# A change to a kernel

A Trainium2 kernel in Tile for eight cores. Each change is traced through the code before it is run; then its result is given, and at the end why.

## The inputs

From the reference program:

~~~python
kernel_name = 'mk_seq_postln_d1_jaxref_r2_bc0283'
_drawn_inputs = setup_float32
def setup_float32(seed: int=0):
    np.random.seed(seed)
    _w = jnp.asarray
    def _L0_attn_setup():
        import jax, jax.numpy as jnp
        import numpy as np
        import math
        HIDDEN = 512
        N_HEADS = 16
        HEAD = HIDDEN // N_HEADS
        key = jax.random.key(0)
        k1, k2, k3 = jax.random.split(key, 3)
        encodings = jax.random.normal(k1, (2, 1024, HIDDEN), dtype=jnp.float32)
        W_attn = jax.random.normal(k2, (HIDDEN, 3 * HIDDEN), dtype=jnp.float32) * 0.02
        b_attn = jnp.zeros((3 * HIDDEN,), dtype=jnp.float32)
        W_out = jax.random.normal(k3, (HIDDEN, HIDDEN), dtype=jnp.float32) * 0.02
        b_out = jnp.zeros((HIDDEN,), dtype=jnp.float32)
        return {'encodings': encodings, 'W_attn': W_attn, 'b_attn': b_attn, 'W_out': W_out, 'b_out': b_out}
    _L0_attn_in = _L0_attn_setup()
    def _L0_ffn_setup():
        import jax, jax.numpy as jnp
        import numpy as np
        CAPACITY_FACTOR = 0.5
        key = jax.random.key(0)
        ks = jax.random.split(key, 5)
        B, S, D, F = (4, 2048, 512, 2048)
        scale_in = 1.0 / np.sqrt(D)
        scale_ff = 1.0 / np.sqrt(F)
        return {'hidden_states': jax.random.normal(ks[0], (B, S, D), dtype=jnp.float32), 'w_router': jax.random.normal(ks[1], (D,), dtype=jnp.float32) * scale_in, 'W1': jax.random.normal(ks[2], (D, F), dtype=jnp.float32) * scale_in, 'b1': jnp.zeros((F,), dtype=jnp.float32), 'W2': jax.random.normal(ks[3], (F, D), dtype=jnp.float32) * scale_ff, 'b2': jnp.zeros((D,), dtype=jnp.float32)}
    _L0_ffn_in = _L0_ffn_setup()
    _d = {'L0_attn_encodings': _L0_attn_in['encodings'], 'L0_attn_W_attn': _L0_attn_in['W_attn'], 'L0_attn_b_attn': _L0_attn_in['b_attn'], 'L0_attn_W_out': _L0_attn_in['W_out'], 'L0_attn_b_out': _L0_attn_in['b_out'], 'L0_ffn_w_router': _L0_ffn_in['w_router'], 'L0_ffn_W1': _L0_ffn_in['W1'], 'L0_ffn_b1': _L0_ffn_in['b1'], 'L0_ffn_W2': _L0_ffn_in['W2'], 'L0_ffn_b2': _L0_ffn_in['b2']}
    _x0 = _d['L0_attn_encodings']
    _d['L0_attn_encodings'] = jax.random.normal(jax.random.fold_in(jax.random.key(0), 1), (8, 1024, 512), dtype=_x0.dtype)
    del _x0
    return _d
def setup_float32(seed=0):
    import zlib
    import numpy as np
    out = dict(_drawn_inputs(seed))
    spreads = {'L0_attn_b_attn': (0.0, 0.1),
     'L0_attn_b_out': (0.0, 0.1),
     'L0_ffn_b1': (0.0, 0.513),
     'L0_ffn_b2': (0.0, 0.358)}
    factors = {'L0_attn_W_attn': 2.955}
    for name, (base, spread) in spreads.items():
        noise = np.random.default_rng([zlib.crc32(name.encode()), seed]).standard_normal(out[name].shape)
        drawn = base * np.exp(spread * noise) if base else spread * noise
        out[name] = jnp.asarray(drawn.astype(out[name].dtype))
    for name, factor in factors.items():
        out[name] = (out[name] * factor).astype(out[name].dtype)
    return out
def setup_inputs():
    return {k: jnp.asarray(v).astype(jnp.bfloat16) for k, v in setup_float32(0).items()}
~~~

## The kernel

This version passes the check below.

~~~python
import math
from collections import deque
from contextlib import ExitStack
from concourse import bass, mybir
from concourse.libnrt import CoreAddress, get_dma_mask_from_physical, logical_to_physical_core_id
BF = mybir.dt.bfloat16
F32 = mybir.dt.float32
F16 = mybir.dt.float16
I32 = mybir.dt.int32
U32 = mybir.dt.uint32
AF = mybir.ActivationFunctionType
ALU = mybir.AluOpType
AX = mybir.AxisListType
ENG = mybir.EngineType
P = 128
B, S, D, F = 8, 1024, 512, 2048
H, HD = 16, 32
KD = D // P
NT = S // P
CW = 256
NCH = S // CW
FT = F // P
KSEL = S // 2
NW = KSEL // P
NE = 6
SURE = KSEL - (NT - NE) * P
EPS = 1e-5
WIN = {1: [(0, 64), (64, 192), (192, 320), (320, 448)], 2: [(448, 576), (576, 704)],
       3: [(704, 832), (832, 960), (960, 1024)]}
XR = D + 4
def input_shard_spec():
    return {"L0_attn_encodings": (("core_a", "core_b", "hbm"), None, None)}
def route(arm):
    r = arm.logical % 8
    root = logical_to_physical_core_id(arm.logical - r, arm.node_id_4)
    to = CoreAddress.from_physical(root)
    return r, dict(pid=to.pnc, routing_id=to.rid,
                   dma_engine_mask=get_dma_mask_from_physical(arm.pa.phys, root))
def arrivals(arm):
    root = logical_to_physical_core_id(arm.logical, arm.node_id_4)
    return sum(get_dma_mask_from_physical(
        logical_to_physical_core_id(arm.logical + r, arm.node_id_4), root).bit_count() for r in range(1, 8))
def kernel(tc, ins, outs):
    nc = tc.nc
    x = ins["L0_attn_encodings"]
    wa, ba = ins["L0_attn_W_attn"], ins["L0_attn_b_attn"]
    wo, bo = ins["L0_attn_W_out"], ins["L0_attn_b_out"]
    wr = ins["L0_ffn_w_router"]
    w1, b1 = ins["L0_ffn_W1"], ins["L0_ffn_b1"]
    w2, b2 = ins["L0_ffn_W2"], ins["L0_ffn_b2"]
    out = outs[0]
    groups = [list(range(8))]
    fin = {w: nc.dram_tensor(f"fin{w}", [S, D], BF) for w in WIN}
    x1d = nc.dram_tensor("x1d", [S, D], BF)
    es = ExitStack()
    cst = es.enter_context(tc.sbuf_pool(name="cst", bufs=1))
    wrk = es.enter_context(tc.sbuf_pool(name="wrk", bufs=2))
    psS = es.enter_context(tc.psum_pool(name="psS", bufs=3))
    psA = es.enter_context(tc.psum_pool(name="psA", bufs=1))
    psF = es.enter_context(tc.psum_pool(name="psF", bufs=1))
    es_att = ExitStack()
    att = es_att.enter_context(tc.sbuf_pool(name="att", bufs=1))
    es_ep = ExitStack()
    ep = es_ep.enter_context(tc.sbuf_pool(name="ep", bufs=12))
    def sc(name, shape, dt):
        return cst.tile(shape, dt, name=name)
    def sa(name, shape, dt):
        return att.tile(shape, dt, name=name)
    xn = sa("xn", [P, NT, D], BF)
    xT = sa("xT", [P, KD, S], BF)
    Wa = sa("Wa", [P, KD, 3 * D], BF)
    x1b = sc("x1b", [P, NT, D], BF)
    Wo = sc("Wo", [P, KD, D], BF)
    W1 = sc("W1", [P, KD, F], BF)
    W2 = sc("W2", [P, FT, D], BF)
    QK = sa("QK", [P, 2, KD, S], BF)
    V = sa("V", [P, NT, H, HD + 1], BF)
    xv = x[0].rearrange("(t p) d -> p t d", p=P)
    wav = wa[:, :].rearrange("(k p) n -> p k n", p=P)
    brow = sc("brow", [32, P], BF)
    warm = sc("warm", [P, 512], BF)
    nc.vector.memset(warm[:], 0.0)
    def load_wa(n0):
        nc.sync.dma_start(out=Wa[:, :, n0:n0 + CW], in_=wav[:, :, n0:n0 + CW])
    nc.sync.dma_start(out=xn[:, 0:2, :], in_=xv[:, 0:2, :])
    load_wa(0)
    load_wa(D)
    nc.scalar.dma_start(out=brow[0:12, :], in_=ba[:].rearrange("(r c) -> r c", c=P))
    nc.scalar.dma_start(out=brow[12:28, :], in_=b1[:].rearrange("(r c) -> r c", c=P))
    nc.scalar.dma_start(out=brow[28:32, :], in_=wr[:].rearrange("(r c) -> r c", c=P))
    for n0 in (CW, D + CW, 2 * D, 2 * D + CW):
        load_wa(n0)
    nc.sync.dma_start(out=xn[:, 2:4, :], in_=xv[:, 2:4, :])
    nc.sync.dma_start(out=xn[:, 4:8, :], in_=xv[:, 4:8, :])
    nc.sync.dma_start(out=Wo[:], in_=wo[:, :].rearrange("(k p) n -> p k n", p=P))
    wrb = sc("wrb", [P, D], BF)
    nc.sync.dma_start(out=wrb[:], in_=wr[:].partition_broadcast(P))
    bob = sc("bob", [P, D], BF)
    nc.sync.dma_start(out=bob[:], in_=bo[:].partition_broadcast(P))
    b2b = sc("b2b", [P, D], BF)
    nc.sync.dma_start(out=b2b[:], in_=b2[:].partition_broadcast(P))
    nc.sync.dma_start(out=W1[:], in_=w1[:, :].rearrange("(k p) n -> p k n", p=P))
    nc.sync.dma_start(out=W2[:], in_=w2[:, :].rearrange("(k p) n -> p k n", p=P))
    idb = sc("idb", [P, P], BF)
    nc.vector.memset(idb[:], 1.0)
    nc.gpsimd.affine_select(out=idb[:], in_=idb[:], pattern=[[1, P]], compare_op=ALU.is_equal,
                            fill=0.0, base=0, channel_multiplier=-1)
    idf = sc("idf", [P, P], F32)
    nc.vector.tensor_copy(idf[:], idb[:])
    tri = sc("tri", [P, P], BF)
    nc.vector.memset(tri[:], 1.0)
    nc.gpsimd.affine_select(out=tri[:], in_=tri[:], pattern=[[1, P]], compare_op=ALU.is_gt,
                            fill=0.0, base=0, channel_multiplier=-1)
    e0 = sc("e0", [P, P], BF)
    nc.vector.memset(e0[:], 0.0)
    nc.vector.memset(e0[0:1, :], 1.0)
    bhl = sc("bhl", [P, 2, D], BF)
    ones = sc("ones", [P, P], BF)
    nc.vector.memset(ones[:], 1.0)
    nc.vector.memset(V[:, :, :, HD:HD + 1], 1.0)
    iof = wrk.tile([P, KSEL], F32, name="iof", tag="xr")
    nc.gpsimd.iota(iof[:], pattern=[[1, KSEL]], base=0, channel_multiplier=0,
                   allow_small_or_imprecise_dtypes=True)
    ioh = sc("ioh", [P, KSEL], F16)
    nc.vector.tensor_scalar(ioh[:], iof[:], -1024.0, None, ALU.add)
    mhalf = sc("mhalf", [P, 2], F32)
    nc.vector.memset(mhalf[:], -0.5)
    pay = sc("pay", [P, NT, 4], BF)
    pidx = sc("pidx", [P, NT, 2], F32)
    nc.gpsimd.iota(pidx[:, :, 0], pattern=[[1, NT]], base=0, channel_multiplier=0,
                   allow_small_or_imprecise_dtypes=True)
    nc.gpsimd.iota(pidx[:, :, 1], pattern=[[0, NT]], base=0, channel_multiplier=1,
                   allow_small_or_imprecise_dtypes=True)
    nc.vector.tensor_copy(pay[:, :, 0:2], pidx[:])
    nwsum = sc("nwsum", [P, 1], F32)
    cb = sc("cb", [P, 1], F32)
    wow = sc("wow", [P, KD], F32)
    wow3 = sc("wow3", [P, KD, 3], BF)
    bias = sc("bias", [P, D], F32)
    bT = sc("bT", [P, 32], F32)
    bTb = sc("bTb", [P, 32], BF)
    R = sc("R", [P, NT, H], F32)
    s_col = sc("s_col", [P, NT], F32)
    C = sc("C", [P, NT, CW], BF)
    cnt = sc("cnt", [P, NT], F32)
    rank = sc("rank", [P, NT], F32)
    PM = sc("PM", [P, NT, KSEL], BF)
    selc = sc("selc", [P, NT], BF)
    nc.vector.memset(selc[:], 0.0)
    place = sc("place", [P, NT], F16)
    gt = sc("gt", [P, NT], F32)
    info = {}
    for w in range(NW):
        info[w] = (sc(f"gate{w}", [P, 1], F32), sc(f"idx{w}", [P, 1], I32), sc(f"xs{w}", [P, D], BF),
                   sc(f"xsT{w}", [P, KD, P], BF))
    turn = [0, True]
    def bank(shape, dt, name):
        turn[0] ^= 1
        if turn[0] and turn[1]:
            return psA.tile(shape, dt, name=name, tag="a")
        return psF.tile(shape, dt, name=name, tag="f")
    def load_xT(t):
        pt = bank([P, 2, KD, P], BF, "ptx")
        for i in range(2):
            for d in range(KD):
                nc.tensor.transpose(pt[:, i, d, :], xn[:, t + i, d * P:(d + 1) * P], idb[:])
        for i in range(2):
            nc.vector.tensor_copy(xT[:, :, (t + i) * P:(t + i + 1) * P], pt[:, i, :, :])
    def qk_mm(ps, g, c0):
        for which in range(2):
            for d in range(KD):
                nc.tensor.matmul(ps[:, which * CW:(which + 1) * CW],
                                 Wa[:, d, which * D + g * P: which * D + (g + 1) * P],
                                 xT[:, d, c0:c0 + CW], start=(d == 0), stop=(d == KD - 1))
    def qk_out(ps, g, c0):
        nc.vector.tensor_tensor(QK[:, :, g, c0:c0 + CW], ps.rearrange("p (w c) -> p w c", w=2),
                                bT[:, g:g + 5:4].unsqueeze(2).to_broadcast([P, 2, CW]), ALU.add)
    def qk(g, j):
        ps = bank([P, 512], F32, "psqm")
        qk_mm(ps[:], g, j * CW)
        qk_out(ps[:], g, j * CW)
    def v_mm(ps, t):
        for d in range(KD):
            nc.tensor.matmul(ps, xT[:, d, t * P:(t + 1) * P], Wa[:, d, 2 * D:3 * D],
                             start=(d == 0), stop=(d == KD - 1))
    def vproj(t):
        ps = bank([P, 512], F32, "psv")
        v_mm(ps[:], t)
        nc.vector.tensor_copy(V[:, t, :, 0:HD], ps[:].rearrange("p (h e) -> p h e", h=H))
    def qk2(gp, j):
        ps = psS.tile([P, 2, 512], F32, name="psq", tag="s")
        for b in range(2):
            qk_mm(ps[:, b, :], 2 * gp + b, j * CW)
        qk_out(ps[:, 0, :], 2 * gp, j * CW)
        qk_out(ps[:, 1, :], 2 * gp + 1, j * CW)
    def v2(t):
        ps = psS.tile([P, 2, 512], F32, name="psv2", tag="s")
        for b in range(2):
            v_mm(ps[:, b, :], t + b)
        for b in range(2):
            nc.vector.tensor_copy(V[:, t + b, :, 0:HD], ps[:, b, :].rearrange("p (h e) -> p h e", h=H))
    scale = 1.0 / math.sqrt(HD)
    E = {}
    def score_unit(j, g, u):
        c0 = j * CW
        diag = u == j
        st = [psS.tile([P, 2, 512], F32, name=f"ps{a}", tag="s") for a in range(2)]
        for kk in range(2):
            kt = 2 * u + kk
            q0 = P if (diag and kk) else 0
            w = CW - q0
            for h in range(4):
                hs = slice(HD * h, HD * (h + 1))
                nc.tensor.matmul(st[h // 2][:, h % 2, kk * CW: kk * CW + w],
                                 QK[hs, 1, g, kt * P:(kt + 1) * P], QK[hs, 0, g, c0 + q0:c0 + CW],
                                 start=True, stop=True)
        n = 384 if diag else 512
        for a in range(2):
            e = ep.tile([P, 2, 512], BF, name="e", tag="e")
            nc.scalar.activation(e[:, :, 0:n], st[a][:, :, 0:n], AF.Exp, scale=scale)
            if diag:
                m = e[:, :, :].rearrange("p h (b c) -> p h b c", c=CW)[:, :, :, 0:P]
                nc.gpsimd.affine_select(out=m, in_=m, pattern=[[0, 2], [0, 2], [1, P]],
                                        compare_op=ALU.is_ge, fill=0.0, base=0, channel_multiplier=-1)
            E[j, g, u, a] = e
    AV = {}
    def av_group(j, g, part=None):
        us = [j] + list(range(j))
        if part != 1:
            AV[j, g] = bank([P, 2, 4, HD + 1], F32, "av")
        av = AV[j, g]
        todo = [(u, kk, qi, h) for u in us for kk in range(2) for h in range(4) for qi in range(2)
                if not (u == j and kk == 1 and qi == 0)]
        for i, (u, kk, qi, h) in enumerate(todo):
            if part is not None and (part == 1) != (u == us[-1]):
                continue
            off = CW if (u == j and kk == 1) else kk * CW + qi * P
            nc.tensor.matmul(av[:, qi, h, :], E[j, g, u, h // 2][:, h % 2, off:off + P],
                             V[:, 2 * u + kk, 4 * g + h, :], start=(i == 0),
                             stop=(i == len(todo) - 1), skip_group_check=True)
        if part == 0:
            return
        rl = R[:, 2 * j:2 * j + 2, 4 * g:4 * g + 4]
        nc.vector.reciprocal(rl, av[:, :, :, HD])
        nc.vector.tensor_tensor(
            on[j][:, :, g * P:(g + 1) * P].rearrange("p q (h e) -> p q h e", h=4), av[:, :, :, 0:HD],
            rl.unsqueeze(3).to_broadcast([P, 2, 4, HD]), ALU.mult)
    on, OT, rs, mv, sr = {}, {}, {}, {}, {}
    def o_transpose(j, g0=0, g1=KD):
        pt = bank([P, g1 - g0, 2, P], BF, "pto")
        for g in range(g0, g1):
            for qi in range(2):
                nc.tensor.transpose(pt[:, g - g0, qi, :], on[j][:, qi, g * P:(g + 1) * P], idb[:])
        nc.vector.tensor_copy(OT[j][:, g0:g1, :].rearrange("p g c -> p (g c)"),
                              pt[:].rearrange("p g q c -> p (g q c)"))
    xrs = {}
    def resid(j):
        for t in (2 * j, 2 * j + 1):
            xrs[t] = wrk.tile([P, D], F32, name="xr", tag="xr")
            nc.gpsimd.tensor_tensor(xrs[t][:], xn[:, t, :], bias[:], ALU.add)
    def out_proj(j, qi):
        if qi == 0:
            mv[j] = wrk.tile([P, 2, 2], F32, name="mv", tag="mv")
        t = 2 * j + qi
        ps = bank([P, 512], F32, "pso")
        xr = xrs[t]
        for g in range(KD):
            nc.tensor.matmul(ps[:], OT[j][:, g, qi * P:(qi + 1) * P], Wo[:, g, :],
                             start=(g == 0), stop=(g == KD - 1))
        r = wrk.tile([P, D], F32, name="r", tag="r", bufs=4)
        rs[j, qi] = r[:]
        nc.vector.tensor_tensor(r[:], ps[:], xr[:], ALU.add)
        st = wrk.tile([P, 6], F32, name="st", tag="st")
        nc.vector.bn_stats(st[:], r[:])
        nc.vector.bn_aggr(mv[j][:, qi, :], st[:])
    def res_begin(ps, t):
        nc.tensor.matmul(ps, idb[:], xn[:, t, :], start=True, stop=False)
        for i in range(2):
            nc.tensor.matmul(ps, e0[:], bhl[:, i, :], start=False, stop=False)
    def res_end(j, qi, ps):
        for g in range(KD):
            nc.tensor.matmul(ps, OT[j][:, g, qi * P:(qi + 1) * P], Wo[:, g, :],
                             start=False, stop=(g == KD - 1))
        rs[j, qi] = ps
    def res_stats(j):
        mv[j] = wrk.tile([P, 2, 2], F32, name="mv", tag="mv")
        for qi in range(2):
            st = wrk.tile([P, 6], F32, name="st", tag="st")
            nc.vector.bn_stats(st[:], rs[j, qi])
            nc.vector.bn_aggr(mv[j][:, qi, :], st[:])
    def raw_mm(j, ps):
        for qi in range(2):
            t = 2 * j + qi
            for g in range(KD):
                nc.tensor.matmul(ps[:, qi, 0:3], OT[j][:, g, qi * P:(qi + 1) * P], wow3[:, g, :],
                                 start=(g == 0), stop=(g == KD - 1))
            for d in range(KD):
                nc.tensor.matmul(ps[:, qi, 3:4], xT[:, d, t * P:(t + 1) * P], bTb[:, 28 + d:29 + d],
                                 start=(d == 0), stop=(d == KD - 1))
    def raw_out(j, ps):
        sr[j] = wrk.tile([P, 2], F32, name="sr", tag="sr")
        nc.vector.reduce_sum(sr[j][:], ps[:], axis=AX.X)
    def raw_scores(j):
        ps = bank([P, 2, 4], F32, "pss")
        raw_mm(j, ps)
        raw_out(j, ps)
    last = {}
    def last_rows():
        for qi in range(2):
            res_begin(last["r"][:, qi, :], NT - 2 + qi)
        for qi in range(2):
            res_end(NCH - 1, qi, last["r"][:, qi, :])
        raw_mm(NCH - 1, last["s"])
    def keep(t0, t1, src):
        for t in range(t0, t1):
            for w in WIN:
                a, b = max(t * P, WIN[w][0][0]) - t * P, min(t * P + P, WIN[w][-1][1]) - t * P
                if a < b:
                    nc.sync.dma_start(out=fin[w][t * P + a:t * P + b, :], in_=src[a:b, t - t0, :])
    x1r = x1d[:, :].rearrange("(t p) d -> p t d", p=P)
    rstd_, nb_ = {}, {}
    def norm_a(j):
        mean, var = mv[j][:, :, 0], mv[j][:, :, 1]
        t1 = wrk.tile([P, 2], F32, name="t1", tag="t1")
        rstd_[j] = wrk.tile([P, 2], F32, name="rstd", tag="rstd")
        nb_[j] = wrk.tile([P, 2], F32, name="nb", tag="nb")
        nc.vector.tensor_scalar(t1[:], var, EPS, None, ALU.add)
        nc.gpsimd.tensor_tensor(rstd_[j][:], t1[:], mhalf[:], ALU.pow)
        nc.vector.scalar_tensor_tensor(nb_[j][:], mean, nwsum[:], sr[j][:], ALU.mult, ALU.add)
    def norm_s(j):
        nc.vector.scalar_tensor_tensor(s_col[:, 2 * j:2 * j + 2], nb_[j][:], cb[:], rstd_[j][:], ALU.add, ALU.mult)
    def norm_b(j, act):
        mean, var, rstd = mv[j][:, :, 0], mv[j][:, :, 1], rstd_[j]
        a = wrk.tile([P, 2], F32, name="a", tag="a")
        t2 = wrk.tile([P, 2], F32, name="t2", tag="t2")
        nm = wrk.tile([P, 2], F32, name="nm", tag="nm")
        nb1 = wrk.tile([P, 2], F32, name="nb1", tag="nb1")
        nb2 = wrk.tile([P, 2], F32, name="nb2", tag="nb2")
        base = wrk.tile([P, 2, D], BF, name="base", tag="base")
        if act:
            nc.gpsimd.tensor_scalar(nm[:], mean, -1.0, None, ALU.mult)
            nc.gpsimd.tensor_tensor(nb1[:], nm[:], rstd[:], ALU.mult)
            for qi in range(2):
                nc.scalar.activation(x1b[:, 2 * j + qi, :], rs[j, qi], AF.Identity,
                                     bias=nb1[:, qi:qi + 1], scale=rstd[:, qi:qi + 1])
        else:
            for qi in range(2):
                nc.vector.tensor_scalar(x1b[:, 2 * j + qi, :], rs[j, qi], mean[:, qi:qi + 1],
                                        rstd[:, qi:qi + 1], ALU.subtract, ALU.mult)
            nc.gpsimd.tensor_scalar(nm[:], mean, -1.0, None, ALU.mult)
        nc.sync.dma_start(out=x1r[:, 2 * j:2 * j + 2, :], in_=x1b[:, 2 * j:2 * j + 2, :])
        nc.gpsimd.tensor_tensor(t2[:], rstd[:], rstd[:], ALU.mult)
        nc.gpsimd.tensor_tensor(t2[:], t2[:], var, ALU.mult)
        nc.gpsimd.tensor_scalar(t2[:], t2[:], EPS / 4, None, ALU.add)
        nc.gpsimd.tensor_tensor(t2[:], t2[:], mhalf[:], ALU.pow)
        nc.gpsimd.tensor_tensor(a[:], t2[:], rstd[:], ALU.mult)
        nc.gpsimd.tensor_tensor(nb2[:], nm[:], a[:], ALU.mult)
        for qi in range(2):
            if act:
                nc.scalar.activation(base[:, qi, :], rs[j, qi], AF.Identity,
                                     bias=nb2[:, qi:qi + 1], scale=a[:, qi:qi + 1])
            else:
                nc.gpsimd.tensor_scalar(base[:, qi, :], rs[j, qi], a[:, qi:qi + 1], nb2[:, qi:qi + 1],
                                        ALU.mult, ALU.add)
        keep(2 * j, 2 * j + 2, base)
    def compare(j):
        pr = bank([P, 2, P], F32, "psr")
        for qi in range(2):
            nc.tensor.transpose(pr[:, qi, :], s_col[:, 2 * j + qi:2 * j + qi + 1].to_broadcast([P, P]), idf[:])
        if j < NCH - 1:
            s2 = wrk.tile([P, 2, P], F32, name="s2", tag="s2")
            nc.vector.tensor_copy(s2[:], pr[:])
            pr = s2
        prf = pr[:].rearrange("p q c -> p (q c)")
        a, b = 2 * j, 2 * j + 1
        nc.vector.tensor_scalar(C[:, a, P:], pr[:, 1, :], s_col[:, a:a + 1], None, ALU.is_le, ALU.add,
                                accum_out=cnt[:, a:a + 1])
        for i, u in enumerate((a, b)):
            dd = C[:, u, i * P:(i + 1) * P]
            nc.vector.scalar_tensor_tensor(dd, pr[:, i, :], s_col[:, u:u + 1], tri[:], ALU.is_le, ALU.mult)
            nc.vector.scalar_tensor_tensor(dd, pr[:, i, :], s_col[:, u:u + 1], dd, ALU.is_lt, ALU.max)
        for u in range(2 * j):
            nc.vector.tensor_scalar(C[:, u, :], prf, s_col[:, u:u + 1], None, ALU.is_le, ALU.add,
                                    accum_out=cnt[:, u:u + 1])
    def ranks(j):
        a, b = 2 * j, 2 * j + 1
        rp = bank([P, 2], F32, "rp")
        for i in range(2):
            us = [a + k for k in range(i + 1)] + list(range(a))
            for n, u in enumerate(us):
                nc.tensor.matmul(rp[:, i:i + 1], C[:, u, i * P:(i + 1) * P], ones[:, 0:1],
                                 start=(n == 0), stop=(n == len(us) - 1))
        if a:
            nc.vector.scalar_tensor_tensor(rank[:, 0:a], rank[:, 0:a], float(2 * P), cnt[:, 0:a],
                                           ALU.add, ALU.subtract)
        nc.vector.scalar_tensor_tensor(rank[:, a:b], rp[:, 0:1], float(P), cnt[:, a:b], ALU.add, ALU.subtract)
        nc.vector.tensor_copy(rank[:, b:b + 1], rp[:, 1:2])
    def setup_a():
        pb = bank([P, 512], F32, "psb")
        for g in range(KD):
            nc.tensor.matmul(pb[:], bTb[:, 8 + g:9 + g].to_broadcast([P, P]), Wo[:, g, :],
                             start=(g == 0), stop=(g == KD - 1))
        nc.vector.tensor_tensor(bias[:], pb[:], bob[:], ALU.add)
    def setup_b():
        nc.vector.tensor_copy(bhl[:, 0, :], bias[:])
        nc.vector.tensor_tensor(bhl[:, 1, :], bias[:], bhl[:, 0, :], ALU.subtract)
    junk = sc("junk", [P, D], BF)
    def setup_c():
        nc.vector.reduce_sum(nwsum[:], wrb[:], axis=AX.X)
        nc.vector.tensor_scalar(nwsum[:], nwsum[:], -1.0, None, ALU.mult)
        nc.vector.scalar_tensor_tensor(junk[:], bias[:], 1.0, wrb[:], ALU.mult, ALU.mult, accum_out=cb[:])
    def setup_w(g):
        nc.vector.scalar_tensor_tensor(junk[:], Wo[:, g, :], 1.0, wrb[:], ALU.mult, ALU.mult,
                                       accum_out=wow[:, g:g + 1])
    def setup_z():
        for i in range(3):
            nc.vector.tensor_copy(wow3[:, :, i], wow[:])
            if i < 2:
                nc.vector.tensor_tensor(wow[:], wow[:], wow3[:, :, i], ALU.subtract)
    def gates(t0, t1):
        nc.scalar.activation(gt[:, t0:t1], s_col[:, t0:t1], AF.Tanh, scale=0.5)
    def pays(t0, t1):
        g = gt[:, t0:t1]
        nc.vector.tensor_scalar(g, g, 0.25, 0.25, ALU.mult, ALU.add)
        nc.vector.tensor_copy(pay[:, t0:t1, 2], g)
        nc.vector.tensor_tensor(pay[:, t0:t1, 3], g, pay[:, t0:t1, 2], ALU.subtract)
    def places(sel, n):
        pp_ = bank([P, NT], F32, "pp_")
        nc.tensor.matmul(pp_[:, 0:n], tri[:], sel[:, 0:n], start=True, stop=False)
        for t in range(n - 1):
            nc.tensor.matmul(pp_[:, t + 1:n], ones[:], sel[:, t:t + 1].to_broadcast([P, n - 1 - t]),
                             start=False, stop=(t == n - 2))
        nc.vector.scalar_tensor_tensor(place[:, 0:n], sel[:, 0:n], -1024.0, pp_[:, 0:n], ALU.mult, ALU.add)
    def certain():
        nc.vector.tensor_scalar(selr[:, 0:NE], rank[:, 0:NE], float(SURE), None, ALU.is_lt)
        places(selr, NE)
        nc.vector.tensor_scalar(selc[:, 0:NE], place[:, 0:NE], P - 1024.0, None, ALU.is_lt)
    def others():
        nc.vector.scalar_tensor_tensor(selr[:], rank[:], float(KSEL), selc[:], ALU.is_lt, ALU.subtract)
        places(selr, NT)
    def onehot(w, t0, t1):
        a = max(w - 1, 0) * P
        nc.vector.tensor_tensor(PM[:, t0:t1, w * P:(w + 1) * P],
                                ioh[:, a:a + P].unsqueeze(1).to_broadcast([P, t1 - t0, P]),
                                place[:, t0:t1].unsqueeze(2).to_broadcast([P, t1 - t0, P]), ALU.is_equal)
    def fetch(w):
        n = NT if w else NE
        gate, idx, xs, xsT = info[w]
        pp = bank([P, 4], F32, "pp")
        for t in range(n):
            nc.tensor.matmul(pp[:], PM[:, t, w * P:(w + 1) * P], pay[:, t, :], start=(t == 0), stop=(t == n - 1))
        pl = wrk.tile([P, 4], F32, name="pl", tag="pl")
        nc.vector.tensor_copy(pl[:], pp[:])
        nc.vector.scalar_tensor_tensor(pl[:, 0:1], pl[:, 0:1], float(P), pl[:, 1:2], ALU.mult, ALU.add)
        nc.vector.tensor_scalar(idx[:], pl[:, 0:1], float(S - 1), None, ALU.min)
        nc.gpsimd.indirect_dma_start(
            out=xs[:], out_offset=None, in_=x1d[:, :],
            in_offset=bass.IndirectOffsetOnAxis(ap=idx[:].bitcast(U32), axis=0))
        nc.vector.tensor_tensor(gate[:], pl[:, 2:3], pl[:, 3:4], ALU.add)
    def gather_T(w, pts):
        n = NT if w else NE
        for d in range(KD):
            pt = pts[d * len(pts) // KD]
            for t in range(n):
                nc.tensor.matmul(pt[:, d % (KD // len(pts)), :], x1b[:, t, d * P:(d + 1) * P],
                                 PM[:, t, w * P:(w + 1) * P], start=(t == 0), stop=(t == n - 1))
        m = KD // len(pts)
        for k, pt in enumerate(pts):
            nc.vector.tensor_copy(info[w][3][:, k * m:(k + 1) * m, :], pt)
    def rows_T(w):
        gate, idx, xs, xsT = info[w]
        pt = bank([P, KD, P], BF, "ptg")
        for d in range(KD):
            nc.tensor.transpose(pt[:, d, :], xs[:, d * P:(d + 1) * P], idb[:])
        nc.vector.tensor_copy(xsT[:], pt[:])
    selr = sc("selr", [P, NT], BF)
    okn = sc("okn", [P, 1], BF)
    flag = sc("flag", [1, 1], I32)
    qoff = sc("qoff", [P, NT], F32)
    nc.gpsimd.iota(qoff[:], pattern=[[P, NT]], base=0, channel_multiplier=0, allow_small_or_imprecise_dtypes=True)
    def guard_a():
        cl = wrk.tile([P, NT * H], F32, name="cl", tag="cl", bufs=1)
        rf = R[:].rearrange("p t h -> p (t h)")
        nc.vector.tensor_scalar(cl[:], rf, 1e-25, 1e25, ALU.max, ALU.min)
        nc.vector.scalar_tensor_tensor(cl[:], rf, 1.0, cl[:], ALU.mult, ALU.is_equal, accum_out=okn[:])
    def guard_b():
        pf = bank([1, 1], F32, "pf")
        nc.tensor.matmul(pf[:], okn[:], ones[:, 0:1], start=True, stop=True)
        nc.vector.tensor_copy(flag[:], pf[:])
    def guard():
        v = nc.values_load(flag[:], min_val=0, max_val=P * NT * H)
        with tc.If(v < P * NT * H, preferred_fallthrough_block=False):
            with tc.sbuf_pool(name="fb", bufs=1) as fb:
                exact(fb)
    def post(j):
        return [lambda: o_transpose(j), lambda: out_proj(j, 0), lambda: out_proj(j, 1),
                lambda: (raw_scores(j), norm_a(j)), lambda: (norm_s(j), norm_b(j, False)),
                lambda: compare(j), lambda: ranks(j)]
    def early():
        return [lambda: (gates(0, NE), certain()), lambda: onehot(0, 0, NE),
                lambda: (pays(0, NE), gather_T(0, [bank([P, KD, P], F32, "ptg")[:]])), lambda: fetch(0)]
    def exact(fb):
        onf = fb.tile([P, NT, D], BF, name="onf")
        base = fb.tile([P, NT, D], BF, name="basef")
        kpos = fb.tile([P, S], F32, name="kpos")
        nc.gpsimd.iota(kpos[:], pattern=[[1, S]], base=0, channel_multiplier=-1,
                       allow_small_or_imprecise_dtypes=True)
        mk = fb.tile([P, S], F32, name="mkf")
        qm = fb.tile([P, 4, P], BF, name="qm")
        nc.vector.memset(qm[:], 0.0)
        sm = fb.tile([P, S], F32, name="sm")
        ng = fb.tile([P, S], F32, name="ng")
        em = fb.tile([P, S], BF, name="em")
        eT = fb.tile([P, NT, P], BF, name="eT")
        oT = fb.tile([P, KD, P], BF, name="oTf")
        c1 = fb.tile([P, 8], F32, name="c1")
        st = fb.tile([P, 6], F32, name="stf")
        with tc.For_i(0, NT, 1) as t:
            td = bass.ds(t, 1)
            with tc.For_i(0, KD, 1) as g:
                for h in range(4):
                    hs = slice(HD * h, HD * (h + 1))
                    nc.vector.tensor_copy(qm[hs, h, :], QK[hs, 0, bass.ds(g, 1), bass.ds(t * P, P)])
                with tc.For_i(0, 4, 1) as h:
                    ps = psS.tile([P, 2, 512], F32, name="psx", tag="s")
                    for k in range(2):
                        nc.tensor.matmul(ps[:, k, :], qm[:, bass.ds(h, 1), :],
                                         QK[:, 1, bass.ds(g, 1), k * 512:(k + 1) * 512], start=True, stop=True)
                    nc.vector.tensor_scalar(mk[:], kpos[:], qoff[:, td], None, ALU.is_le)
                    nc.vector.tensor_tensor(sm[:], ps[:].rearrange("p a c -> p (a c)"), mk[:], ALU.mult)
                    nc.vector.tensor_scalar(ng[:], mk[:], 1.0, 10000.0 / scale, ALU.subtract, ALU.mult)
                    nc.vector.tensor_tensor(sm[:], sm[:], ng[:], ALU.add)
                    nc.vector.reduce_max(c1[:, 0:1], sm[:], axis=AX.X)
                    nc.vector.tensor_scalar(c1[:, 0:1], c1[:, 0:1], -scale, None, ALU.mult)
                    nc.scalar.activation(em[:], sm[:], AF.Exp, bias=c1[:, 0:1], scale=scale)
                    pt = psF.tile([P, NT, P], BF, name="ptx2", tag="f")
                    for k in range(NT):
                        nc.tensor.transpose(pt[:, k, :], em[:, k * P:(k + 1) * P], idb[:])
                    nc.vector.tensor_copy(eT[:], pt[:])
                    av = psF.tile([P, HD + 1], F32, name="avx", tag="f")
                    for k in range(NT):
                        nc.tensor.matmul(av[:], eT[:, k, :], V[:, k, bass.ds(g * 4 + h, 1), :],
                                         start=(k == 0), stop=(k == NT - 1))
                    nc.vector.reciprocal(c1[:, 1:2], av[:, HD:HD + 1])
                    nc.vector.tensor_scalar(onf[:, td, bass.ds(g * P + h * HD, HD)], av[:, 0:HD],
                                            c1[:, 1:2], None, ALU.mult)
            pt = psF.tile([P, KD, P], BF, name="ptx3", tag="f")
            for g in range(KD):
                nc.tensor.transpose(pt[:, g, :], onf[:, td, g * P:(g + 1) * P], idb[:])
            nc.vector.tensor_copy(oT[:], pt[:])
            ps = psF.tile([P, D], F32, name="psx3", tag="f")
            for g in range(KD):
                nc.tensor.matmul(ps[:], oT[:, g, :], Wo[:, g, :], start=(g == 0), stop=(g == KD - 1))
            r = sm[:, 0:D]
            nc.vector.tensor_tensor(r, ps[:], bias[:], ALU.add)
            nc.vector.tensor_tensor(r, r, xn[:, td, :], ALU.add)
            nc.vector.bn_stats(st[:], r)
            nc.vector.bn_aggr(c1[:, 2:4], st[:])
            nc.vector.tensor_scalar(c1[:, 4:5], c1[:, 3:4], EPS, None, ALU.add)
            nc.gpsimd.tensor_tensor(c1[:, 4:5], c1[:, 4:5], mhalf[:, 0:1], ALU.pow)
            nc.vector.tensor_scalar(r, r, c1[:, 2:3], c1[:, 4:5], ALU.subtract, ALU.mult)
            nc.vector.scalar_tensor_tensor(ng[:, 0:D], r, 1.0, wrb[:], ALU.mult, ALU.mult, accum_out=s_col[:, td])
            nc.vector.tensor_copy(x1b[:, td, :], r)
            nc.vector.tensor_tensor(c1[:, 5:6], c1[:, 4:5], c1[:, 4:5], ALU.mult)
            nc.vector.tensor_scalar(c1[:, 5:6], c1[:, 5:6], c1[:, 3:4], EPS / 4, ALU.mult, ALU.add)
            nc.gpsimd.tensor_tensor(c1[:, 5:6], c1[:, 5:6], mhalf[:, 0:1], ALU.pow)
            nc.vector.tensor_scalar(base[:, td, :], r, c1[:, 5:6], None, ALU.mult)
        nc.sync.dma_start(out=x1r[:, 0:NE, :], in_=x1b[:, 0:NE, :])
        keep(0, NE, base)
        ps = psS.tile([P, NT, P], F32, name="psx4", tag="s")
        for t in range(NE):
            nc.tensor.transpose(ps[:, t, :], s_col[:, t:t + 1].to_broadcast([P, P]), idf[:])
        n = NE * P
        sr_, lt, eq = sm[:, 0:n], mk[:, 0:n], ng[:, 0:n]
        nc.vector.tensor_copy(sr_, ps[:].rearrange("p t c -> p (t c)")[:, 0:n])
        with tc.For_i(0, NE, 1) as u:
            ud = bass.ds(u, 1)
            nc.vector.tensor_scalar(lt, kpos[:, 0:n], qoff[:, ud], None, ALU.is_lt)
            nc.vector.scalar_tensor_tensor(eq, sr_, s_col[:, ud], lt, ALU.is_equal, ALU.mult, accum_out=c1[:, 6:7])
            nc.vector.tensor_scalar(eq, sr_, s_col[:, ud], None, ALU.is_gt, ALU.add, accum_out=c1[:, 7:8])
            nc.vector.tensor_tensor(rank[:, ud], c1[:, 6:7], c1[:, 7:8], ALU.add)
        for step in early():
            step()
        nc.vector.tensor_copy(on[NCH - 1][:], onf[:, NT - 2:NT, :])
        o_transpose(NCH - 1)
        last_rows()
    units = [(j, g, u) for j in range(NCH) for g in range(KD) for u in [j] + list(range(j))]
    with es, tc.manual_schedule(engines={ENG.PE, ENG.DVE, ENG.Activation}):
        wp = psF.tile([P, 512], F32, name="wp", tag="f")
        for _ in range(8):
            nc.tensor.matmul(wp[:], warm[:, 0:P], warm[:], start=True, stop=True)
        load_xT(0)
        pt = psA.tile([P, 32], BF, name="ptb", tag="a")
        nc.tensor.transpose(pt[:], brow[:], idb[0:32, 0:32])
        nc.vector.tensor_copy(bT[:], pt[:])
        nc.vector.tensor_copy(bTb[:], pt[:])
        for j in range(NCH):
            on[j] = att.tile([P, 2, D], BF, name="on", tag="on", bufs=NCH)
            OT[j] = att.tile([P, KD, CW], BF, name="OT", tag="OT", bufs=NCH)
        L = NCH - 1
        F1 = {
            4: [lambda: qk(2, 1)], 5: [lambda: qk(3, 1), setup_b], 6: [lambda: vproj(4), setup_c],
            7: [lambda: vproj(5)], 8: [lambda: qk(0, 2)],
            9: [lambda: qk(1, 2)], 10: [lambda: out_proj(0, 0)],
            11: [lambda: out_proj(0, 1), setup_z],
            12: [lambda: raw_scores(0), lambda: norm_a(0)],
            13: [lambda: qk(2, 2), lambda: norm_s(0), lambda: norm_b(0, False)], 14: [lambda: compare(0)],
            15: [lambda: out_proj(1, 0)], 16: [lambda: ranks(0)], 17: [lambda: qk(3, 2)],
            18: [lambda: raw_scores(1), lambda: norm_a(1)],
            19: [lambda: vproj(6), lambda: norm_s(1), lambda: norm_b(1, False)], 20: [lambda: vproj(7)],
            21: [lambda: compare(1)], 22: [lambda: qk(0, 3)], 23: [lambda: ranks(1)],
            24: [lambda: qk(1, 3)], 25: [lambda: out_proj(2, 0)], 26: [lambda: out_proj(2, 1)],
            27: [lambda: raw_scores(2), lambda: norm_a(2)],
            28: [lambda: qk(2, 3), lambda: norm_s(2), lambda: norm_b(2, False)], 29: [lambda: compare(2)],
            31: [lambda: ranks(2), lambda: gates(0, NE), certain], 32: [lambda: qk(3, 3)],
            33: [lambda: onehot(0, 0, NE)], 34: [lambda: pays(0, NE), lambda: gather_T(0, [bank([P, KD, P], F32, "ptg")[:]])],
            35: [lambda: fetch(0)], 36: [lambda: o_transpose(L, 1, 2)], 37: [lambda: o_transpose(L, 2, 3)],
        }
        F2 = {
            4: [setup_a], 5: [lambda: load_xT(4)], 8: [lambda: resid(0), lambda: o_transpose(0)],
            12: [lambda: resid(1), lambda: o_transpose(1)], 16: [lambda: out_proj(1, 1)], 17: [lambda: load_xT(6)],
            24: [lambda: resid(2), lambda: o_transpose(2)], 32: [lambda: o_transpose(L, 0, 1)],
        }
        qk2(0, 0)
        score_unit(*units[0])
        qk2(1, 0)
        load_xT(2)
        score_unit(*units[1])
        v2(0)
        score_unit(*units[2])
        av_group(0, 0)
        qk2(0, 1)
        setup_w(0)
        score_unit(*units[3])
        av_group(0, 1)
        setup_w(1)
        v2(2)
        setup_w(2)
        setup_w(3)
        av_group(0, 2)
        for n in range(3, len(units)):
            j, g, u = units[n]
            if n + 1 < len(units):
                score_unit(*units[n + 1])
            if n + 1 == len(units):
                last["r"] = psS.tile([P, 2, 512], F32, name="pso3", tag="s")
                av_group(j, g, 0)
                res_begin(last["r"][:, 0, :], NT - 2)
            for step in F1.get(n, []):
                step()
            if n > 3 and u == j:
                av_group(*units[n - 1][:2])
            for step in F2.get(n, []):
                step()
        av_group(L, KD - 1, 1)
        res_begin(last["r"][:, 1, :], NT - 1)
        turn[1] = False
        last["s"] = psA.tile([P, 2, 4], F32, name="pss3", tag="a")
        o_transpose(L, 3, 4)
        guard_a()
        res_end(L, 0, last["r"][:, 0, :])
        guard_b()
        res_end(L, 1, last["r"][:, 1, :])
        raw_mm(L, last["s"])
        es_ep.close()
        guard()
        nc.scalar.activation(warm[0:1, 0:1], mhalf[0:1, 0:1], AF.Gelu_apprx_tanh)
        res_stats(L)
        raw_out(L, last["s"])
        norm_a(L)
        norm_s(L)
        es_att.close()
        ffn = es.enter_context(tc.sbuf_pool(name="ffn", bufs=2))
        hT = {}
        def up(w, q):
            if q == 0:
                hT[w] = ffn.tile([P, FT, P], BF, name="hT", tag="hT")
            xsT, hp = info[w][3], psS.tile([P, 2, 512], F32, name="hp", tag="s")[:, 0, :]
            for ff in range(4):
                f = q * 4 + ff
                for d in range(KD):
                    nc.tensor.matmul(hp[:, ff * P:(ff + 1) * P], W1[:, d, f * P:(f + 1) * P], xsT[:, d, :],
                                     start=(d == 0), stop=(d == KD - 1))
            for ff in range(4):
                f = q * 4 + ff
                nc.scalar.activation(hT[w][:, f, :], hp[:, ff * P:(ff + 1) * P], AF.Gelu_apprx_tanh,
                                     bias=bT[:, 12 + f:13 + f])
        yps, yx = {}, {}
        def down(w, q0, q1):
            if q0 == 0:
                yps[w] = psA.tile([P, 512], F32, name="yp", tag="a")
            for f in range(q0 * 4, q1 * 4):
                nc.tensor.matmul(yps[w][:], hT[w][:, f, :], W2[:, f, :], start=(f == 0), stop=(f == FT - 1))
        lnv = {}
        def finish(w):
            finish_a(w)
            finish_b(w)
        def finish_a(w):
            gate, idx, xs, xsT = info[w]
            xb = ffn.tile([P, D], F32, name="xb", tag="xb")
            nc.vector.scalar_tensor_tensor(xb[:], b2b[:], gate[:], xs[:], ALU.mult, ALU.add)
            u_ = ffn.tile([P, D], F32, name="u_", tag="u_")
            nc.vector.scalar_tensor_tensor(u_[:], yps[w][:], gate[:], xb[:], ALU.mult, ALU.add)
            st = ffn.tile([P, 6], F32, name="st2", tag="st")
            mv2 = ffn.tile([P, 2], F32, name="mv2", tag="mv2")
            nc.vector.bn_stats(st[:], u_[:])
            nc.vector.bn_aggr(mv2[:], st[:])
            t1 = ffn.tile([P, 1], F32, name="t12", tag="t12")
            nc.vector.tensor_scalar(t1[:], mv2[:, 1:2], EPS / 4, None, ALU.add)
            nc.gpsimd.tensor_tensor(t1[:], t1[:], mhalf[:, 0:1], ALU.pow)
            lnv[w] = u_, mv2, t1
        def finish_b(w):
            gate, idx, xs, xsT = info[w]
            u_, mv2, t1 = lnv[w]
            yb = ffn.tile([P, XR], BF, name="yb", tag="yb")
            yx[w] = yb
            nc.vector.tensor_scalar(yb[:, 0:D], u_[:], mv2[:, 0:1], t1[:], ALU.subtract, ALU.mult)
            if w > 1:
                nc.vector.tensor_copy(yb[:, D:D + 2].bitcast(I32), idx[:])
                nc.vector.tensor_scalar(yb[:, D + 2:D + 4], idx[:].to_broadcast([P, 2]),
                                        float(WIN[w][0][0]), None, ALU.is_lt)
            for v in range(max(w, 1), NW):
                nc.gpsimd.indirect_dma_start(
                    out=fin[v][:, :], out_offset=bass.IndirectOffsetOnAxis(ap=idx[:].bitcast(U32), axis=0),
                    in_=yb[:, 0:D], in_offset=None)
                if w and v == w:
                    send(w)
        def send(w):
            for arm in tc.SwitchCoreId([ENG.Pool, ENG.SP], n=128):
                r, to = route(arm)
                if r:
                    for k, (a, b) in enumerate(WIN[w]):
                        cc.remote_dma(land[w][k][:, r - 1], fin[w][a:b, :],
                                      remote_sem=sem[w, k], **to)
                    if w > 1:
                        cc.remote_dma(landT[w][:, r], yx[w][:], remote_sem=sem[w, "t"], **to)
                    continue
                a, b = WIN[w][0][0], WIN[w][-1][1]
                nc.sync.dma_start(out=out[0, a:b, :], in_=fin[w][a:b, :])
                if w == 1:
                    cc.wait_entry_barrier(synchronizes=[land[1][0][:]])
                for k, (a, b) in enumerate(WIN[w]):
                    cc.wait_inc(sem[w, k], arrivals(arm), acquire=[land[w][k][:]])
                    nc.sync.dma_start(out=out[1:, a:b, :].rearrange("b p d -> p b d"), in_=land[w][k][:])
                if w > 1:
                    cc.wait_inc(sem[w, "t"], arrivals(arm), acquire=[landT[w][:]])
        def late_rows():
            mk = ffn.tile([P, NW, B], F32, name="mk", bufs=1)
            m1 = ffn.tile([P, 1], BF, name="m1", bufs=1)
            nc.vector.memset(mk[:], 0.0)
            for i in landT:
                nc.vector.tensor_copy(mk[:, i, 1:], landT[i][:, 1:, D + 2])
                nc.vector.tensor_copy(mk[:, i, 0:1], yx[i][:, D + 2:D + 3])
            with nc.allow_low_precision("a count of at most 24"):
                nc.vector.reduce_sum(m1[:], mk[:].rearrange("p i b -> p (i b)"), axis=AX.X)
            pf = psF.tile([1, 1], F32, name="pl8", tag="f")
            nc.tensor.matmul(pf[:], m1[:], ones[:, 0:1], start=True, stop=True)
            nc.vector.tensor_copy(late[:], pf[:])
            v = nc.values_load(late[:], min_val=0, max_val=P * B * NW)
            with tc.If(v > 0, preferred_fallthrough_block=False):
                for i in landT:
                    for r in range(B):
                        row = landT[i][:, r, :] if r else yx[i][:]
                        ix = ffn.tile([P, 1], I32, name="ix", tag="ix")
                        nc.vector.tensor_scalar(ix[:], row[:, D:D + 2].bitcast(I32), r * S, None, ALU.add)
                        nc.gpsimd.indirect_dma_start(
                            out=out[:, :, :].rearrange("b s d -> (b s) d"),
                            out_offset=bass.IndirectOffsetOnAxis(ap=ix[:].bitcast(U32), axis=0),
                            in_=row[:, 0:D], in_offset=None)
        land = {w: [ffn.tile([b - a, B - 1, D], BF, name=f"land{w}{k}", bufs=1)
                    for k, (a, b) in enumerate(WIN[w])] for w in WIN}
        landT = {w: ffn.tile([P, B, XR], BF, name=f"landT{w}", bufs=1) for w in range(2, NW)}
        late = ffn.tile([1, 1], I32, name="late", bufs=1)
        for i in landT:
            nc.vector.memset(landT[i][:, :, D:XR], 0.0)
        shared = [t[:] for w in land for t in land[w]] + [t[:] for t in landT.values()]
        keys = [(w, k) for w in WIN for k in range(len(WIN[w]))] + [(w, "t") for w in landT]
        with tc.collective(replica_groups=groups, shared_outs=shared, sems=len(keys)) as cc:
            sem = dict(zip(keys, cc.sems))
            up(0, 0)
            up(0, 1)
            compare(L)
            up(0, 2)
            norm_b(L, True)
            up(0, 3)
            gates(NE, NT)
            down(0, 0, 2)
            ranks(L)
            down(0, 2, 3)
            others()
            down(0, 3, 4)
            onehot(1, 0, 4)
            onehot(1, 4, NT)
            onehot(2, 0, NT)
            gather_T(1, [psF.tile([P, 2, P], F32, name="ptg", tag="f")[:],
                         psS.tile([P, 2, 512], F32, name="ptg1", tag="s")[:, 0, 0:2 * P].rearrange("p (d c) -> p d c", c=P)])
            pays(NE, NT)
            up(1, 0)
            fetch(1)
            fetch(2)
            up(1, 1)
            up(1, 2)
            finish_a(0)
            onehot(3, 0, NT)
            up(1, 3)
            finish_b(0)
            down(1, 0, 2)
            fetch(3)
            down(1, 2, 3)
            rows_T(2)
            down(1, 3, 4)
            up(2, 0)
            finish(1)
            for q in range(1, 4):
                up(2, q)
            rows_T(3)
            down(2, 0, 4)
            up(3, 0)
            finish(2)
            for q in range(1, 4):
                up(3, q)
            down(3, 0, 4)
            finish(3)
        late_rows()
~~~

## The check

Each version is built for the chip and then run in the instruction-level simulator with its race detector on. The run must end, and the outputs must be finite and agree with the reference within bounds. A version can fail by a data race, a semaphore race, a deadlock, NaN or inf, wrong values, a read of memory that it has not written, or a refusal by the build. The simulator fills memory that was never written with NaN and refuses most reads of bytes that still belong to an earlier tile. Tile gives a tile its slot at its first write; tiles of one tag take their slots in the order in which the code first writes them, while other ready work may be reordered; a deadlock over slots is found when the kernel is built. The race detector takes semaphore waits and drains, with what follows from them, as order. Queue order serves between TensorE's matmuls and transposes, except in the row-tile case below; on another engine it does not order a compute instruction's write after an earlier compute instruction's read, whatever the distance. It also counts as data races, when nothing orders them, two engines on one PSUM bank and 32-partition quadrant, reads included; two matmuls from different row tiles of one tiling mode into one bank and quadrant; and two Pool instructions in which different Q7 cores both read or both write the same 16 partitions, the cores being counted from each operand's start partition. A wait on an engine's compute instruction covers its earlier compute instructions. Most reads of SBUF or PSUM bytes last written under another tensor's name are refused, padding included.

## Change 1, to the kernel above

~~~diff
--- before.py
+++ after.py
@@ -25,8 +25,8 @@
 NE = 6
 SURE = KSEL - (NT - NE) * P
 EPS = 1e-5
-WIN = {1: [(0, 64), (64, 192), (192, 320), (320, 448)], 2: [(448, 576), (576, 704)],
-       3: [(704, 832), (832, 960), (960, 1024)]}
+WIN = {1: [(0, 128), (128, 256), (256, 384), (384, 500)], 2: [(500, 628), (628, 750)],
+       3: [(750, 878), (878, 960), (960, 1024)]}
 XR = D + 4
 def input_shard_spec():
     return {"L0_attn_encodings": (("core_a", "core_b", "hbm"), None, None)}
~~~

### Trace

1. One hunk: `WIN` changes. Window 1 ends at 500 instead of 448 and is cut 128, 128, 128, 116. Window 2 is 500 to 750, cut 128 and 122. Window 3 is 750 to 1024, cut 128, 82, 64. Touched are the `land` shapes, `keep` slices, `send` slices, the flag threshold `WIN[w][0][0]`, and through that flag `late_rows`. Chunk counts stay 4, 2, 3, so `keys` and the semaphores keep their number.

2. Shapes and space. The longest chunk is 128 rows, legal as a partition count. Each `land` tile is `[b - a, B - 1, D]`, 7*512*2 = 7168 bytes per partition whatever b - a is, and there are still nine. Space does not move.

3. `keep` coverage. t=0: window 1 gives 0..128. t=3 (rows 384..511): window 1 gives a=0, b=116; window 2 gives a=116, b=128. t=5 (640..767): window 2 gives 0..110, window 3 gives 110..128. t=7: window 3 only. Every row of each window is filled in its `fin[w]`. The partition starts 116 and 110 belong to operands of plain `dma_start` copies, and such a copy has no quadrant start rule.

4. Does 116, 122 or 82 rows upset `wait_inc(sem[w, k], arrivals(arm))`? `arrivals` counts mask bits, not rows. How a remote DMA spreads 116 rows over its masked engines is not in the printed lines, and the Trainium skill does not say; no fault is claimed here.

5. Which rows does each worker hold? `certain` takes rank below SURE = 512 - 2*128 = 256 within the first 768 rows, a third of them; `place < P - 1024` keeps the first 128, reaching about row 384. `others` places the remaining 384 selected rows in index order: worker 1 the first 128, worker 2 the next, worker 3 the last. Worker 2 therefore starts after 256 selected rows, near row 512, and worker 3 after 384, near row 768.

6. How wide is the spread? Drawing 512 of 1024, the count in the first 512 rows has deviation about 8, which is about 16 rows; at 768 it is about 14 rows. The old edges 448 and 704 lay 64 rows below the expected starts, four deviations. The new ones lie 12 and 18 below, about 0.75 and 1.3. Over eight batches, a row of worker 2 below 500 or of worker 3 below 750 is very probable.

7. Is such a row lost on the root? `finish_b` scatters worker 2 into `fin[2]` and `fin[3]` only, and window 1 has already gone out. The flag `idx < WIN[w][0][0]` becomes 1, `late` is positive, and `late_rows` rewrites all rows of workers 2 and 3 from `landT` and `yx`. `yb` has two buffers and w=2, 3 own them last, so `yx` is intact. The root's values survive.

8. What does a non-root core do with its own late row? `late_rows` stands outside `SwitchCoreId`. `mk[:, i, 0:1]` is copied from that core's own `yx[i]`, so `late` becomes positive there also and `tc.If(v > 0` is entered. The loop takes `landT[i][:, r, :]` for r = 1..7.

9. Who wrote those bytes there? `cc.remote_dma(landT[w][:, r], ...)` targets the root alone (`route` builds `to` from `root`). Locally only `nc.vector.memset(landT[i][:, :, D:XR], 0.0)` ran, covering columns 512..515. Columns 0..511 have no writer on cores 1..7, yet `in_=row[:, 0:D]` reads them. `ffn` opens after `es_att.close()` and `es_ep.close()`, so those bytes are either an earlier tile's or never written.

10. Further on that path, `ix` is 0 + r*S on all 128 partitions, so one scatter names a single row 128 times; the Trainium skill's DMA page requires unique indices. It follows the bad source read.

11. Weighing: formerly the branch was practically never taken, so the unwritten columns stayed unread. The edges at 500 and 750 make it likely to be taken on a non-root core, where the scatter's source was never written. The forecast is a refused read of unwritten or stale `landT` bytes. Remaining doubt: the drawn data may happen to have no late row on cores 1..7, or unused cores' reads may go unpunished.

Verdict before the run: it reads memory that it has not written, or goes out of bounds (chance of passing: 24 in 100).

### Result

The version read memory that it had not written, or went out of bounds.

~~~text
concourse.bass_interp.WorkerFailure: Worker process crashed during simulation: 5 (exit code 1)
Worker 5 raised RuntimeError: Attempt to read data for sbuf tensor landT2_2431 (id: 238) accessed memory that's potentially conflicting with
- OT_244 (line 599, id: 73)
- OT_246 (line 599, id: 75)
~~~

## Trying a fix

Steps 8 and 9 found it. The message's worker 5 is one of the cores 1..7. Its read of `landT2`, the `landT` tile for w = 2, meets bytes of two `OT` tiles from `att`, closed before `ffn` opened. The repair is to keep a non-root flag out of `late`.

~~~diff
--- before.py
+++ after.py
@@ -744,4 +744,5 @@
                     nc.sync.dma_start(out=out[1:, a:b, :].rearrange("b p d -> p b d"), in_=land[w][k][:])
                 if w > 1:
+                    nc.sync.dma_start(out=own[:, w, :], in_=yx[w][:, D + 2:D + 4])
                     cc.wait_inc(sem[w, "t"], arrivals(arm), acquire=[landT[w][:]])
         def late_rows():
@@ -751,5 +752,5 @@
             for i in landT:
                 nc.vector.tensor_copy(mk[:, i, 1:], landT[i][:, 1:, D + 2])
-                nc.vector.tensor_copy(mk[:, i, 0:1], yx[i][:, D + 2:D + 3])
+                nc.vector.tensor_copy(mk[:, i, 0:1], own[:, i, 0:1])
             with nc.allow_low_precision("a count of at most 24"):
                 nc.vector.reduce_sum(m1[:], mk[:].rearrange("p i b -> p (i b)"), axis=AX.X)
@@ -772,4 +773,6 @@
         landT = {w: ffn.tile([P, B, XR], BF, name=f"landT{w}", bufs=1) for w in range(2, NW)}
         late = ffn.tile([1, 1], I32, name="late", bufs=1)
+        own = ffn.tile([P, NW, 2], BF, name="own", bufs=1)
+        nc.vector.memset(own[:], 0.0)
         for i in landT:
             nc.vector.memset(landT[i][:, :, D:XR], 0.0)
~~~

Only the root arm copies its flag into `own`; elsewhere `own` and the flag columns of `landT` stay zero, so `v > 0` is false and `row[:, 0:D]` is never read there. The root still counts all eight flags. The tile adds 16 bytes per partition before padding, and two small DMAs. The root's branch now probably runs and could show a second fault, as could the 116, 122 or 82 row sends. These risks look moderate. Chance of passing: 77 in 100.

The patched version passed the check.

The run confirms that the build accepts the patch and that the check passes with the windows of 500 and 750 kept; the version was not run on a chip. It cures the fault: off the root the branch stays shut, so the unfilled columns have no reader there. Nothing of the change is given up; the cost is the tile `own` with its memset and two small DMAs.

## Why change 1 failed

In the check, most reads of a buffer are allowed only on a core where its bytes have been written, and these columns of `landT` are written on the root alone. `route` builds its target from `root`, whereas `late_rows` runs on every core and took its flag from that core's own `yx[i]`. Before the change the same lines stood, protected by the starts 448 and 704, about 64 rows below the expected positions.

On a chip a non-root core would scatter stale bytes into its own `out`; whether that copy counts is not printed, so harm is unclear.

The trace in hindsight. The forecast was right. Steps 8 and 9 decided it, and they hold, as do the recounted figures: 7168 bytes, deviations of about 16 and 14 rows, margins of 12 and 18.

The result settles step 11's two doubts: a late row did occur off the root, and such a read is punished, the bytes being an earlier tile's. Step 4's open question on 116 rows is answered in the simulator by the patched version, whose windows are those of the change. Step 10's repeated index is a second fault on the same path, for r from 1; with the flags zero off the root, the patched version does not reach it there.

To carry over. When a change makes a rarely taken branch likely, check on every core that enters it who wrote each byte the branch reads, above all for landing buffers that only the root receives.
